# A change to a kernel

A Trainium2 kernel in raw Bass. Each change is traced through the code before it is run; then its result is given, and at the end why.

## The inputs

From the reference program:

~~~python
kernel_name = 'mk_vit_tower_cls_d1_tok_img4096_r4_cd5f4c'
~~~

The reference program's inputs, by name, type and shape:

~~~text
x: float32 [32, 64, 64, 2]
cls_tok: float32 [1, 1, 1024]
L0_tok_A_abslog: float32 [64, 64]
L0_tok_A_phase: float32 [64, 64]
L0_attn_Wq: float32 [1024, 32, 32]
L0_attn_bq: float32 [32, 32]
L0_attn_Wk: float32 [1024, 32, 8]
L0_attn_bk: float32 [32, 8]
L0_attn_Wv: float32 [1024, 32, 8]
L0_attn_bv: float32 [32, 8]
L0_ffn_W: float32 [1024, 1024]
L0_ffn_bias: float32 [1024]
L0_ffn_A: float32 [16, 16, 1024]
L0_ffn_Bf: float32 [16, 1024, 16]
L0_ffn_coeffs: float32 [16]
L0_ffn_scales: float32 [16]
~~~

## The kernel

This version passes the check below. Parts that the changes do not touch are left out, as marked.

~~~python
from contextlib import ExitStack
import concourse.bass as bass
import numpy as np
from concourse import mybir
ALU = mybir.AluOpType
ACT = mybir.ActivationFunctionType
AX_X = mybir.AxisListType.X
F32 = mybir.dt.float32
F32R = mybir.dt.float32r
P = 128
C, H, N, L = 32, 64, 64, 1024
K = L // P
R, S, B = 4, 4, 8
D, G, J = 32, 8, 4
QK = 2 * G * D
QKV = 3 * G * D
ER = 256
GROUPS = 1 + H // R
GV = G + 1
EPS = 1e-5
T_B1, T_B2, T_AR, T_AI, T_ALL = 0, 16, 32, 40, 48
Z_B, Z_A, Z_V, Z_ALL = 0, 16, 24, 32
HALVES = 2
RING = 4
RING = 4
LORA_BANKS = 3
F_LO_POOL = 3
W_PARTS = ["keys and values, 0", "keys and values, 1", "queries"]
WEIGHT_ORDER = [0, 1, 2, 3, 4, *W_PARTS[:2], 5, W_PARTS[2], 6, 7]
F1_FIRST, F1_SECOND, QK_FIRST = 5, 2 * K + 2, 8
C_ID, C_PERM, C_MV, C_MQ, C_MK, C_POW = 0, 128, 256, 260, 264, 268
C_OFF = C_POW + Z_ALL
C_ALL = C_OFF + 1
ROUND = 1.5 * 2.0 ** 23
INV_HI = float(np.floor(2.0 ** 14 / (2 * np.pi)) / 2.0 ** 14)
INV_LO = float(1 / (2 * np.pi) - INV_HI)
TWO_PI = 6.283185
# ... lines 38 to 51 left out
def part_maps():
    m = np.zeros((P, 5, P), np.float32)
    n = np.arange(N)
    for i, ((top, top_sign), (low, low_sign)) in enumerate([
            ((1, -1), (0, 1)), ((0, 1), (0, 1)), ((1, 1), (1, 1)), ((0, 1), (1, -1)), ((1, -1), (0, -1))]):
        m[N * top + n, i, n] = top_sign
        m[N * low + n, i, N + n] = low_sign
    return m
class Chain:
    def __init__(self, eng, sem):
        self.eng, self.sem, self.n, self.past = eng, sem, 0, 0
    def __call__(self, ins):
        self.n += 1
        ins.then_inc(self.sem, 1)
        self.eng.wait_ge(self.sem, self.past + self.n)
    def enter(self, i, per_pass):
        self.past, self.at, self.per_pass = i * per_pass, self.n, per_pass
    def leave(self, passes):
        assert self.n - self.at == self.per_pass, (self.n - self.at, self.per_pass)
        self.n, self.past = self.at + passes * self.per_pass, 0
def tower(nc, x, modes, cls, wq, wkv, bq, bkv, wt, fbias, fa, fb, gates, const, maps, out):
    ctx = ExitStack()
    with ctx:
        sem = lambda name: ctx.enter_context(nc.semaphore(name))
        def sb(name, shape, dt=F32, into=ctx):
            return into.enter_context(nc.sbuf_tensor(name, shape, dt))
# ... lines 78 to 92 left out
        qkv_bias, ffn_bias = sb("qkv_bias", [P, QKV]), sb("ffn_bias", [P, L])
        clst = sb("clst", [P, K])
        stat = sb("stat", [P, 16])
        half = sb("half", [P, 1])
        ident = cst[:, C_ID:C_ID + P]
# ... lines 98 to 101 left out
        T = ctx.enter_context(nc.psum_tensor("T", [P, L], F32))
        Q = ctx.enter_context(nc.psum_tensor("Q", [P, L], F32))
        HT = ctx.enter_context(nc.psum_tensor("HT", [P, L], F32))
        F = ctx.enter_context(nc.psum_tensor("F", [P, L], F32))
        O = F[:, 0:B * R * GV].rearrange("p (b r g) -> p b r g", b=B, r=R)
        OTOK = F[:, 512:768]
        OT = F[:, 768:1024].rearrange("p (q n) -> p q n", q=2)
        scratch = [nc.dram_tensor(f"qk_scratch{i}", (2, G, P, D), F32, kind="Internal").ap()
                   for i in range(2)]
        with ExitStack() as early:
# ... lines 112 to 140 left out
            GD = G * D
            halves = [slice(H // HALVES * i, H // HALVES * (i + 1)) for i in range(HALVES)]
            w_parts = [(slice(0, K // 2), slice(GD, QKV)), (slice(K // 2, K), slice(GD, QKV)), (slice(0, K), slice(0, GD))]
            with nc.Block() as block:
                @block.sync
                def _(sp):
                    for i in range(2):
                        sp.dma_start(mode[N * i:N * i + N, :, :], modes).then_inc(modes_in, 16)
                    sp.dma_start(cst[:, :], const).then_inc(modes_in, 16)
                    sp.dma_start(gate[:, 0:4], gates).then_inc(a_in, 16)
                    sp.dma_start(lora_a[:, :, :], fa.rearrange("(q p) n -> p q n", p=P)).then_inc(a_in, 16)
                    sp.dma_start(lora_b[:, :, :], fb.rearrange("(q p) n -> p q n", p=P)).then_inc(b_in, 16)
                    for i in range(2):
                        ks = slice(K // 2 * i, K // 2 * (i + 1))
                        sp.dma_start(stage[:, ks, :], wt.rearrange("(a k) n -> a k n", k=K)[:, ks, :]).then_inc(wt_in[i], 16)
                    sp.dma_start(part[:, :, :], maps).then_inc(small_in, 16)
                    sp.dma_start(wsum[:, :, GD:], wkv.rearrange("(a k) n -> a k n", k=K)).then_inc(wkv_in, 16)
                    for k in range(K):
                        if k >= RING:
                            sp.wait_ge(wq_summed, k - RING + 1)
                        sp.dma_start(ring[:, k % RING, :], wq.rearrange("(a k) n -> a k n", k=K)[:, k, :]).then_inc(wq_in[k % RING], 16)
                    sp.dma_start(clst[:, :], cls.rearrange("(a k) -> a k", k=K)).then_inc(small_in, 16)
                    sp.dma_start(bq_raw[:, :], bq.partition_broadcast(P)).then_inc(small_in, 16)
                    sp.dma_start(qkv_bias[:, GD:], bkv.partition_broadcast(P)).then_inc(small_in, 16)
                    sp.dma_start(ffn_bias[:, :], fbias.partition_broadcast(P)).then_inc(small_in, 16)
                @block.gpsimd
                def _(pool):
                    g = nc.gpsimd
                    link = Chain(pool, pool0)
                    pool.wait_ge(modes_in, 3 * 16)
                    power = cst[:, C_POW:C_POW + Z_ALL].unsqueeze(1).to_broadcast([P, H // HALVES, Z_ALL])
                    wide = lambda a, hs: a[:, hs].unsqueeze(2).to_broadcast([P, H // HALVES, Z_ALL])
                    pool.wait_ge(phases_ready, 1)
                    for hs in halves:
                        g.tensor_tensor(rest[:, hs, :], wide(small[:, 1, :], hs), power, ALU.mult).then_inc(rest_ready, 1)
# ... lines 176 to 241 left out
                def _(pe):
                    mm = nc.tensor.matmul
                    def experts(k):
                        for o in range(2):
                            for q in range(2):
                                m = mm(banks[k % LORA_BANKS][:, 512 * o:512 * o + 512], lora_a[:, q, P * k:P * k + P],
                                       lora_b[:, q, 512 * o:512 * o + 512], start=(q == 0), stop=False)
                    def less_mean(k):
                        for o in range(2):
                            for n, t in enumerate((ksum_hi, ksum_lo)):
                                m = mm(banks[k % LORA_BANKS][:, 512 * o:512 * o + 512], minus[:, :], t[:, 512 * o:512 * o + 512],
                                       start=False, stop=(n == 1))
                        m.then_inc(lora_done, 1)
                    def to_parts(which, powers):
                        for o in range(2):
                            src = powers(o)
                            m = mm(F[:, 512 * o:512 * o + int(np.prod(src.shape[1:]))], part[:, which[o], :], src, start=True, stop=True)
                        m.then_inc(mapped, 1)
# ... lines 260 to 278 left out
                    for k in range(LORA_BANKS, K):
# ... lines 280 to 282 left out
                        if k == LORA_BANKS:
                            pe.wait_ge(parts_copied, 1)
                            pe.wait_ge(kv_summed, 1)
                            mm(F[:, 0:2 * GD], ones[:, :], kv_sum, start=True, stop=True).then_inc(kv_mean, 1)
                        if k == LORA_BANKS + 1:
                            pe.wait_ge(wq_summed, K)
# ... lines 289 to 292 left out
                def _(dve):
# ... lines 294 to 317 left out
                    for q in range(2):
                        v.tensor_scalar(lora_a[:, q, :], lora_a[:, q, :], gate[:, 4 + q:5 + q], gate[:, q:q + 1],
                                        ALU.subtract, ALU.mult).then_inc(lora_scaled, 1)
                    off = cst[:, C_OFF:C_OFF + 1]
                    power = cst[:, C_POW:C_POW + Z_ALL].unsqueeze(1).to_broadcast([P, H // HALVES, Z_ALL])
                    for i, hs in enumerate(halves):
# ... lines 324 to 329 left out
                        link(v.tensor_scalar(a, t, ROUND, ROUND, ALU.add, ALU.subtract))
                        v.tensor_tensor(a, t, a, ALU.subtract).then_inc(args_ready, 1)
                    dve.wait_ge(wt_in[1], 16)
                    tt(ksum[:, 1, :], stage[:, K // 2, :], stage[:, K // 2 + 1, :], ALU.add)
# ... lines 334 to 343 left out
                    def sum_wq(k):
                        dve.wait_ge(wq_in[k % RING], 16 * (k // RING + 1))
                        v.tensor_reduce(wsum[:, k, 0:GD], ring[:, k % RING, :].rearrange("p (n j) -> p n j", j=J),
                                        AX_X, ALU.add).then_inc(wq_summed, 1)
                    def merge(k):
                        dve.wait_ge(lora_done, k + 1)
                        v.tensor_tensor(stage[:, k, :], stage[:, k, :], banks[k % LORA_BANKS][:, :], ALU.add).then_inc(merged, 1)
                    def f_lo(k):
                        dve.wait_ge(f_hi_done, k + 1)
                        link(v.tensor_tensor(fl[:, k, :], stage[:, k, :], fh[:, k, :].bitcast(F32), ALU.subtract))
                    def centre(i):
                        ks, at = w_parts[i]
                        dve.wait_ge(kv_mean if i < 2 else q_mean, 1)
                        mean = F[:, at.start - GD:at.stop - GD] if i < 2 else F[:, 2 * GD:3 * GD]
                        w = wsum[:, ks, at]
                        v.tensor_tensor(w, w, mean.unsqueeze(1).to_broadcast(list(w.shape)), ALU.subtract).then_inc(centred, 1)
                    for k in range(RING):
                        sum_wq(k)
# ... lines 362 to 390 left out
                    dve.wait_ge(small_in, 5 * 16)
                    v.tensor_reduce(qkv_bias[:, 0:GD], bq_raw[:, :].rearrange("p (n j) -> p n j", j=J), AX_X, ALU.add).then_inc(wq_summed, 1)
                    merge(4)
                    centre(0)
# ... lines 395 to 403 left out
                    link(v.tensor_tensor(wl[:, ks, at], wsum[:, ks, at], wh[:, ks, at].bitcast(F32), ALU.subtract))
                    merge(7)
                    f_lo(6)
                    f_lo(7)
        hh = [sb(f"hh{i}", [P, K, P], F32R) for i in range(2)]
        hl = [sb(f"hl{i}", [P, K, P], F32R) for i in range(2)]
        xc = sb("xc", [P, 2, R * C])
        xr, xi = (xc[:, i, :].rearrange("p (r c) -> p r c", r=R) for i in range(2))
        pm, pt = sb("pm", [P, R, K, C]), sb("pt", [P, R, K, C])
        qm, qt = sb("qm", [P, R, 8, 16]), sb("qt", [P, R, 8, 16])
        htok = [sb(f"htok{i}", [P, K, P]) for i in range(2)]
        yo = sb("yo", [P, L])
        E = sb("E", [P, L])
        ET = sb("ET", [P, B * S, D])
        QA, KB = sb("QA", [P, B, R, D]), sb("KB", [P, B, S, D])
        qkc = sb("qkc", [P, 2, B, D])
        qk, vs, vt = sb("qk", [P, QK]), sb("vs", [P, G * D]), sb("vt", [P, G, 32])
        VB = sb("VB", [P, B * S, R, GV])
        on, ot = sb("on", [P, G, 32]), sb("ot", [P, G * D])
        mx, rden = sb("mx", [P, B * S]), sb("rden", [P, B * R])
        bn = sb("bn", [P, 2, 12])
        var1, rs1, var2, rs2 = (stat[:, i + 4:i + 5] for i in range(4))
        mv1, mv2 = sb("mv1", [P, 2]), sb("mv2", [P, 2])
        names = """x_in term_ready powers_ready q_ready tok_done hi_done lo_done trans_done htok_ready
                 var1_ready rs1_ready qk_done qk_evac v_done vt_ready vb_ready qk_written qk_in
                 kb_ready qb_ready s_done sub_done exp_done et_ready o_done ot_ready ott_done csum_done
                 c_ready hi2_done lo2_done otok_read var2_ready h2b_ready f0_done f1_done y0_done y_ready
                 y_out filled dve_passed sp_passed dve_chain act_chain pool_chain""".split()
        s = {n: sem(n) for n in names}
        LAST = GROUPS - 1
        FIRST, PASSES = 3, (LAST - 4) // 2
        def parts(i):
            if not isinstance(i, int):
                return True, True, True, True
            return i >= 1, 0 <= i <= LAST, i < LAST, i + 1 < LAST
        def at_least(i, n):
            return not isinstance(i, int) or i >= n
        def steps(eng, step, chain=None, per_pass=0):
            for i in range(-1, FIRST):
                step(i, i % 2)
            with eng.Fori(0, PASSES) as n:
                if chain:
                    chain.enter(n, per_pass)
                for m in range(2):
                    step(2 * n + (FIRST + m), (FIRST + m) % 2)
            if chain:
                chain.leave(PASSES)
            for i in range(FIRST + 2 * PASSES, LAST + 2):
                step(i, i % 2)
        with nc.Block() as block:
            @block.sync
            def _(sp):
                def wait(name, count):
                    sp.wait_ge(s[name], count)
                    sp.sem_inc(s["sp_passed"])
                def step(i, u):
                    ffn, attend, load, ahead = parts(i)
                    if ahead:
                        if at_least(i, 0):
                            wait("powers_ready", i + 1)
                            wait("term_ready", i + 1)
                        for half_ in range(2):
                            sp.dma_start(xc[N * half_:N * half_ + N, :, :], x[:, :, bass.ds((i + 1) * (R * C), R * C)]).then_inc(s["x_in"], 16)
                    if ffn:
                        wait("y_ready", i)
                        for r in range(R):
                            if isinstance(i, int) and i == 1:
                                n = C // R
                                sp.dma_start(out[n * r:n * r + n, 0, :], yo[n * r:n * r + n, :]).then_inc(s["y_out"], 16)
                            else:
                                sp.dma_start(out[:, bass.ds((i - 2) * R + (1 + r), 1), :].rearrange("c o n -> c (o n)"),
                                             yo[C * r:C * r + C, :]).then_inc(s["y_out"], 16)
                    if load:
                        wait("qk_evac", i + 2)
                        if at_least(i, 1):
                            wait("qk_in", 16 * i)
                        sp.dma_start(scratch[1 - u].rearrange("i g t d -> t (i g) d"),
                                     qk[:, :].rearrange("p (i d) -> p i d", d=D)).then_inc(s["qk_written"], 16)
                        wait("qk_written", 16 * (i + 2))
                        if at_least(i, 0):
                            wait("qb_ready", i + 1)
                            wait("kb_ready", i + 1)
                        sp.dma_start(qkc[:, :, :, :].rearrange("p i b d -> p i (b d)"),
                                     scratch[1 - u].rearrange("i g (rs b) d -> (g rs) i (b d)", b=B)).then_inc(s["qk_in"], 16)
                steps(sp, step)
                sp.wait_ge(s["y_out"], 64 * GROUPS)
            @block.gpsimd
            def _(pool):
                g = nc.gpsimd
                link = Chain(pool, s["pool_chain"])
                g.tensor_copy(VB[:, :, :, G], mask_v.unsqueeze(1).to_broadcast([P, B * S, R])).then_inc(s["filled"], 1)
                def step(i, u):
                    ffn, attend, load, ahead = parts(i)
                    if ahead:
                        p4 = bass.ds((i + 1) * R, R)
                        pool.wait_ge(s["x_in"], 32 * (i + 2))
                        if at_least(i, 0):
                            pool.wait_ge(s["powers_ready"], i + 1)
                        g.tensor_tensor(pt[:, :, :, :], xi.unsqueeze(2).to_broadcast([P, R, K, C]),
                                        u2[:, p4, :].unsqueeze(3).to_broadcast([P, R, K, C]), ALU.mult).then_inc(s["term_ready"], 1)
                    if attend:
                        pool.wait_ge(s["lo_done"], i + 1)
                        pool.wait_ge(s["hi_done"], i + 1)
                        pool.wait_ge(s["et_ready"], i + 1)
                        g.tensor_tensor(E[:, :], hh[u][:, :, :].bitcast(F32).rearrange("p k n -> p (k n)"),
                                        hl[u][:, :, :].bitcast(F32).rearrange("p k n -> p (k n)"), ALU.add).then_inc(s["csum_done"], 1)
                    if ahead:
                        if at_least(i, 0):
                            pool.wait_ge(s["tok_done"], i + 1)
                        big = lambda at: tab[:, p4, at:at + 8].unsqueeze(3).to_broadcast([P, R, 8, 16])
                        low = lambda at: tab[:, p4, at:at + 16].unsqueeze(2).to_broadcast([P, R, 8, 16])
                        link(g.tensor_tensor(qm[:, :, :, :], big(T_AR), low(T_B1), ALU.mult))
                        link(g.tensor_tensor(qt[:, :, :, :], big(T_AI), low(T_B2), ALU.mult))
                        g.tensor_tensor(qm[:, :, :, :], qm[:, :, :, :], qt[:, :, :, :], ALU.add).then_inc(s["q_ready"], 1)
                        pool.wait_ge(s["q_ready"], i + 2)
                    if load:
                        pool.wait_ge(s["var1_ready"], i + 2)
                        g.tensor_tensor(rs1, var1, half[:, :], ALU.pow).then_inc(s["rs1_ready"], 1)
                        pool.wait_ge(s["qk_in"], 16 * (i + 2))
                        if at_least(i, 0):
                            pool.wait_ge(s["s_done"], i + 1)
                        g.tensor_tensor(QA[:, :, :, :], qkc[:, 0, :, :].unsqueeze(2).to_broadcast([P, B, R, D]),
                                        mask_q.unsqueeze(1).unsqueeze(3).to_broadcast([P, B, R, D]), ALU.mult).then_inc(s["qb_ready"], 1)
                    if attend:
                        pool.wait_ge(s["var2_ready"], i + 1)
                        link(g.tensor_tensor(rs2, var2, half[:, :], ALU.pow))
                        t = htok[u][:, :, :].rearrange("p k a -> p (k a)")
                        g.tensor_tensor(t, t, ffn_bias[:, :], ALU.add).then_inc(s["h2b_ready"], 1)
                steps(pool, step, link, 2 * 3)
            @block.scalar
            def _(act):
                a_ = nc.scalar
                link = Chain(act, s["act_chain"])
                def step(i, u):
                    ffn, attend, load, ahead = parts(i)
                    if attend:
                        act.wait_ge(s["sub_done"], i + 1)
                        a_.activation(E[:, :], E[:, :], ACT.Exp, scale=float(D ** -0.5)).then_inc(s["exp_done"], 1)
                    if load:
                        if at_least(i, 0):
                            act.wait_ge(s["tok_done"], i + 1)
                            m = a_.activation(hh[1 - u][:, :, :].rearrange("p k (r c) -> p r k c", r=R),
                                              T[:, :].rearrange("p (r k c) -> p r k c", r=R, k=K), ACT.Copy)
                        else:
                            m = a_.activation(hh[1 - u][:, :, :], clst[:, :].unsqueeze(2).to_broadcast([P, K, P]), ACT.Copy)
                        m.then_inc(s["hi_done"], 1)
                        act.wait_ge(s["trans_done"], i + 2)
                        if at_least(i, 1):
                            act.wait_ge(s["y_ready"], i)
                        a_.activation(htok[1 - u][:, :, :].rearrange("p k a -> p (k a)"), HT[:, :], ACT.Copy).then_inc(s["htok_ready"], 1)
                    if attend:
                        act.wait_ge(s["c_ready"], i + 1)
                        a_.activation(hh[u][:, :, :].rearrange("p k n -> p (k n)"), E[:, :], ACT.Copy).then_inc(s["hi2_done"], 1)
                    if load:
                        act.wait_ge(s["qk_in"], 16 * (i + 2))
                        if at_least(i, 0):
                            act.wait_ge(s["s_done"], i + 1)
                        for q in range(S):
                            m = a_.activation(KB[:, :, q, :], qkc[:, 1, :, :], ACT.Copy, scale=mask_k[:, q:q + 1])
                            if q < S - 1:
                                link(m)
                        m.then_inc(s["kb_ready"], 1)
                        act.wait_ge(s["vt_ready"], i + 2)
                        act.wait_ge(s["filled"], 1)
                        if at_least(i, 0):
                            act.wait_ge(s["o_done"], i + 1)
                        for r in range(R):
                            m = a_.activation(VB[:, :, r, 0:G], vt[:, :, :].rearrange("p g n -> p n g"), ACT.Copy, scale=mask_v[:, r:r + 1])
# ... lines 572 to 576 left out
            def _(pe):
                mm = nc.tensor.matmul
                def passes(dst, u, hi, lo, cols):
                    of = [(hh[u], k, w) for k in range(K) for w in (hi, lo)] + [(hl[u], k, hi) for k in range(K)]
                    return [lambda n=n, a=a, k=k, w=w: mm(dst, a[:, k, :], w[:, k, cols], start=(n == 0), stop=(n == 3 * K - 1))
                            for n, (a, k, w) in enumerate(of)]
                def run(group):
                    for one in group:
                        m = one()
                    return m
                def step(i, u):
                    ffn, attend, load, ahead = parts(i)
                    if ffn:
                        f0 = passes(F[:, 0:512], 1 - u, fh, fl, slice(0, 512))
                        f1 = passes(F[:, 512:1024], 1 - u, fh, fl, slice(512, 1024))
                        pe.wait_ge(s["hi2_done"], i)
                        run(f0[:2 * K])
                        pe.wait_ge(s["lo2_done"], i)
                        run(f0[2 * K:]).then_inc(s["f0_done"], 1)
                        pe.wait_ge(s["otok_read"], i)
                        run(f1[:F1_FIRST])
                    if attend:
                        pe.wait_ge(s["qb_ready"], i + 1)
                        pe.wait_ge(s["kb_ready"], i + 1)
                        for b in range(B):
                            m = mm(T[:, P * b:P * b + P], QA[:, b, :, :].rearrange("p r d -> p (r d)"),
                                   KB[:, b, :, :].rearrange("p s e -> p (s e)"), start=True, stop=True)
                        m.then_inc(s["s_done"], 1)
                    if ffn:
                        run(f1[F1_FIRST:F1_SECOND])
                    if load and at_least(i, 0):
                        pe.wait_ge(s["powers_ready"], i + 1)
                        pe.wait_ge(s["q_ready"], i + 1)
                        pe.wait_ge(s["sub_done"], i + 1)
                        for r in range(R):
                            m = mm(T[:, 256 * r:256 * r + 256], qm[:, r, :, :].rearrange("p a b -> p (a b)"),
                                   pm[:, r, :, :].rearrange("p k c -> p (k c)"), start=True, stop=True)
                        m.then_inc(s["tok_done"], 1)
                    if ffn:
                        run(f1[F1_SECOND:]).then_inc(s["f1_done"], 1)
                    if load:
                        queries = passes(Q[:, 0:QK], 1 - u, wh, wl, slice(0, QK))
                        pe.wait_ge(s["hi_done"], i + 2)
                        if at_least(i, 0):
                            pe.wait_ge(s["qk_evac"], i + 1)
                        run(queries[:QK_FIRST])
                        pe.wait_ge(s["lo_done"], i + 2)
                        if at_least(i, 0):
                            pe.wait_ge(s["htok_ready"], i + 1)
                        for k in range(K):
                            for n, a in enumerate((hh[1 - u], hl[1 - u])):
                                m = mm(HT[:, P * k:P * k + P], a[:, k, :].bitcast(F32), ident, start=(n == 0), stop=(n == 1), is_transpose=True)
                        m.then_inc(s["trans_done"], 1)
                    if attend:
                        pe.wait_ge(s["et_ready"], i + 1)
                        pe.wait_ge(s["vb_ready"], i + 1)
                        if ffn:
                            pe.wait_ge(s["y0_done"], i)
                        for n in range(B * S):
                            b, q = n // S, n % S
                            m = mm(O[32 * q:32 * q + 32, b, :, :].rearrange("p r g -> p (r g)"),
                                   ET[:, n, :], VB[:, B * q + b, :, :].rearrange("p r g -> p (r g)"), start=True, stop=True)
                        m.then_inc(s["o_done"], 1)
                    if load:
                        run(queries[QK_FIRST:]).then_inc(s["qk_done"], 1)
                    if attend:
                        pe.wait_ge(s["ot_ready"], i + 1)
                        if ffn:
                            pe.wait_ge(s["y_ready"], i)
                        mm(OTOK[:, :], perm, ot[:, :], start=True, stop=True)
                        for q in range(2):
                            m = mm(OT[:, q, :], ot[:, P * q:P * q + P], perm, start=True, stop=True)
                        m.then_inc(s["ott_done"], 1)
                    if load:
                        if at_least(i, 0):
                            pe.wait_ge(s["vt_ready"], i + 1)
                        run(passes(Q[:, QK:QKV], 1 - u, wh, wl, slice(QK, QKV))).then_inc(s["v_done"], 1)
                steps(pe, step)
            @block.vector
            def _(dve):
                v = nc.vector
                link = Chain(dve, s["dve_chain"])
                tt = lambda o, a, b, op: link(v.tensor_tensor(o, a, b, op))
                def signal(ins, name, count):
                    ins.then_inc(s[name], 1)
                    dve.wait_ge(s[name], count)
                def variance(t, stats, mv, var, name, count):
                    for n in range(2):
                        link(v.bn_stats(stats[:, 6 * n:6 * n + 6], t[:, 4 * n:4 * n + 4, :].rearrange("p k a -> p (k a)")))
                    dve.sem_inc(s["dve_passed"])
                    link(v.bn_aggr(mv[:, :], stats))
                    signal(v.tensor_scalar(var, mv[:, 1:2], EPS, None, ALU.add), name, count)
                def step(i, u):
                    ffn, attend, load, ahead = parts(i)
                    def rows(n):
                        at = slice(512 * n, 512 * n + 512)
                        return v.scalar_tensor_tensor(
                            yo[:, at].rearrange("p (a k) -> p a k", k=K), F[:, at].rearrange("p (a k) -> p a k", k=K), rs2,
                            htok[1 - u][:, :, 64 * n:64 * n + 64].rearrange("p k a -> p a k"), ALU.mult, ALU.add)
                    if attend:
                        dve.wait_ge(s["s_done"], i + 1)
                        sc = T[:, :].rearrange("p (n e) -> p n e", e=D)
                        link(v.tensor_reduce(mx[:, :], sc, AX_X, ALU.max))
                        signal(v.tensor_tensor(E[:, :].rearrange("p (n e) -> p n e", e=D), sc,
                                               mx[:, :].unsqueeze(2).to_broadcast([P, B * S, D]), ALU.subtract), "sub_done", i + 1)
                    if ffn:
                        dve.wait_ge(s["f0_done"], i)
                        dve.wait_ge(s["h2b_ready"], i)
                        if at_least(i, 2):
                            dve.wait_ge(s["y_out"], 64 * (i - 1))
                        signal(rows(0), "y0_done", i)
                    if attend:
                        dve.wait_ge(s["exp_done"], i + 1)
                        signal(v.transpose(ET[:, :, :].rearrange("p n d -> p (n d)"), E[:, :]), "et_ready", i + 1)
                    if load and at_least(i, 0):
                        dve.wait_ge(s["tok_done"], i + 1)
                        dve.wait_ge(s["hi_done"], i + 2)
                        if ffn:
                            dve.wait_ge(s["f1_done"], i)
                        spread = lambda t: t[:, :, :].rearrange("p k (r c) -> p r k c", r=R)
                        signal(v.tensor_tensor(spread(hl[1 - u]), T[:, :].rearrange("p (r k c) -> p r k c", r=R, k=K),
                                               spread(hh[1 - u]).bitcast(F32), ALU.subtract), "lo_done", i + 2)
                    elif load:
                        dve.wait_ge(s["hi_done"], 1)
                        signal(v.tensor_tensor(hl[1 - u][:, :, :], clst[:, :].unsqueeze(2).to_broadcast([P, K, P]),
                                               hh[1 - u][:, :, :].bitcast(F32), ALU.subtract), "lo_done", 1)
                    if ffn:
                        dve.wait_ge(s["f1_done"], i)
                        signal(rows(1), "y_ready", i)
                    if ahead:
                        dve.wait_ge(s["x_in"], 32 * (i + 2))
                        if at_least(i, 0):
                            dve.wait_ge(s["tok_done"], i + 1)
                        tt(pm[:, :, :, :], xr.unsqueeze(2).to_broadcast([P, R, K, C]),
                           u1[:, bass.ds((i + 1) * R, R), :].unsqueeze(3).to_broadcast([P, R, K, C]), ALU.mult)
                        dve.wait_ge(s["term_ready"], i + 2)
                        signal(v.tensor_tensor(pm[:, :, :, :], pm[:, :, :, :], pt[:, :, :, :], ALU.add), "powers_ready", i + 2)
                    if load:
                        dve.wait_ge(s["htok_ready"], i + 2)
                        if at_least(i, 0):
                            dve.wait_ge(s["rs1_ready"], i + 1)
                        variance(htok[1 - u], bn[:, 0, :], mv1, var1, "var1_ready", i + 2)
                    if attend:
                        dve.wait_ge(s["o_done"], i + 1)
                        link(v.reciprocal(rden[:, :].rearrange("p (b r) -> p b r", b=B), O[:, :, :, G]))
                        flat = F[:, 0:B * R * GV].rearrange("p (n g) -> p g n", g=GV)[:, 0:G, :]
                        tt(on[:, :, :], flat, rden[:, :].unsqueeze(1).to_broadcast([P, G, 32]), ALU.mult)
                        if at_least(i, 1):
                            dve.wait_ge(s["ott_done"], i)
                        signal(v.transpose(ot[:, :].rearrange("p (q d gh) -> p gh q d", q=2, gh=4),
                                           on[:, :, :].rearrange("p (gh q) n -> p gh q n", q=2)), "ot_ready", i + 1)
                    if load:
                        dve.wait_ge(s["rs1_ready"], i + 2)
                        dve.wait_ge(s["qk_done"], i + 2)
                        if at_least(i, 0):
                            dve.wait_ge(s["qk_written"], 16 * (i + 1))
                        signal(v.scalar_tensor_tensor(qk[:, :], Q[:, 0:QK], rs1, qkv_bias[:, 0:QK], ALU.mult, ALU.add), "qk_evac", i + 2)
                    if attend:
                        dve.wait_ge(s["ott_done"], i + 1)
                        dve.wait_ge(s["csum_done"], i + 1)
                        c = E[:, :].rearrange("p (q m n) -> p q m n", q=2, m=J)
                        signal(v.tensor_tensor(c, c, OT[:, :, :].unsqueeze(2).to_broadcast([P, 2, J, P]), ALU.add), "c_ready", i + 1)
                        t = htok[u]
                        c = t[:, :, :].rearrange("p (q m) a -> p q m a", q=2)
                        signal(v.tensor_tensor(c, c, OTOK.rearrange("p (q a) -> p q a", q=2).unsqueeze(2).to_broadcast([P, 2, J, P]),
                                               ALU.add), "otok_read", i + 1)
                        dve.wait_ge(s["hi2_done"], i + 1)
                        signal(v.tensor_tensor(hl[u][:, :, :].rearrange("p k n -> p (k n)"), E[:, :],
                                               hh[u][:, :, :].bitcast(F32).rearrange("p k n -> p (k n)"), ALU.subtract), "lo2_done", i + 1)
                    if load:
                        dve.wait_ge(s["v_done"], i + 2)
                        link(v.scalar_tensor_tensor(vs[:, :], Q[:, QK:QKV], rs1, qkv_bias[:, QK:QKV], ALU.mult, ALU.add))
                        if at_least(i, 0):
                            dve.wait_ge(s["vb_ready"], i + 1)
                        signal(v.transpose(vt[:, :, :].rearrange("p g n -> p (g n)"), vs[:, :]), "vt_ready", i + 2)
                    if attend:
                        if at_least(i, 1):
                            dve.wait_ge(s["h2b_ready"], i)
                        variance(t, bn[:, 1, :], mv2, var2, "var2_ready", i + 1)
                steps(dve, step, link, 2 * 11)
def kernel(x, cls_tok, L0_tok_A_abslog, L0_tok_A_phase, L0_attn_Wq, L0_attn_bq, L0_attn_Wk, L0_attn_bk,
# ... lines 758 to 760 left out
    def by_group(w):
        w = np.asarray(w)
        w = w.reshape(*w.shape[:-1], G, w.shape[-1] // G)
        w = np.moveaxis(w, -2, -3)
        return w.reshape(*w.shape[:-3], -1)
# ... lines 766 to 784 left out
    ins = [nc.dram_tensor(f"in_{n}", a.shape, mybir.dt.from_np(a.dtype), kind="ExternalInput").ap()
           for n, a in arrays.items()]
    y = nc.dram_tensor("out_rows", (C, H + 1, L), F32, kind="ExternalOutput").ap()
# ... lines 788 to 791 left out
~~~

## The check

Each version is built for the chip and then run in the instruction-level simulator with its race detector on. The run must end, and the outputs must be finite and agree with the reference within bounds. A version can fail by a data race, a semaphore race, a deadlock, NaN or inf, wrong values, a read of memory that it has not written, or a refusal by the build. The simulator fills memory that was never written with NaN and refuses most reads of bytes that still belong to an earlier tile.

## Change 1, to the kernel above

~~~diff
--- before.py
+++ after.py
@@ -407,26 +407,28 @@
                     f_lo(7)
         hh = [sb(f"hh{i}", [P, K, P], F32R) for i in range(2)]
         hl = [sb(f"hl{i}", [P, K, P], F32R) for i in range(2)]
+        hw = [sb(f"hw{i}", [P, K, P]) for i in range(2)]
         xc = sb("xc", [P, 2, R * C])
         xr, xi = (xc[:, i, :].rearrange("p (r c) -> p r c", r=R) for i in range(2))
         pm, pt = sb("pm", [P, R, K, C]), sb("pt", [P, R, K, C])
-        qm, qt = sb("qm", [P, R, 8, 16]), sb("qt", [P, R, 8, 16])
+        qm = sb("qm", [P, R, 8, 16])
+        qt = pt[:, :, :, :].rearrange("p r k c -> p (r k c)")[:, 0:R * P].rearrange("p (r a b) -> p r a b", r=R, a=8)
         htok = [sb(f"htok{i}", [P, K, P]) for i in range(2)]
-        yo = sb("yo", [P, L])
         E = sb("E", [P, L])
         ET = sb("ET", [P, B * S, D])
         QA, KB = sb("QA", [P, B, R, D]), sb("KB", [P, B, S, D])
         qkc = sb("qkc", [P, 2, B, D])
-        qk, vs, vt = sb("qk", [P, QK]), sb("vs", [P, G * D]), sb("vt", [P, G, 32])
+        qk, vt = sb("qk", [P, QK]), sb("vt", [P, G, 32])
         VB = sb("VB", [P, B * S, R, GV])
         on, ot = sb("on", [P, G, 32]), sb("ot", [P, G * D])
+        vs = on[:, :, :].rearrange("p g n -> p (g n)")
         mx, rden = sb("mx", [P, B * S]), sb("rden", [P, B * R])
         bn = sb("bn", [P, 2, 12])
         var1, rs1, var2, rs2 = (stat[:, i + 4:i + 5] for i in range(4))
         mv1, mv2 = sb("mv1", [P, 2]), sb("mv2", [P, 2])
-        names = """x_in term_ready powers_ready q_ready tok_done hi_done lo_done trans_done htok_ready
+        names = """x_in term_ready powers_ready q_ready tok_done hi_done whole_done lo_done trans_done htok_ready
                  var1_ready rs1_ready qk_done qk_evac v_done vt_ready vb_ready qk_written qk_in
-                 kb_ready qb_ready s_done sub_done exp_done et_ready o_done ot_ready ott_done csum_done
+                 kb_ready qb_ready s_done sub_done exp_done et_ready o_done ot_ready ott_done
                  c_ready hi2_done lo2_done otok_read var2_ready h2b_ready f0_done f1_done y0_done y_ready
                  y_out filled dve_passed sp_passed dve_chain act_chain pool_chain""".split()
         s = {n: sem(n) for n in names}
@@ -469,10 +471,10 @@
                         for r in range(R):
                             if isinstance(i, int) and i == 1:
                                 n = C // R
-                                sp.dma_start(out[n * r:n * r + n, 0, :], yo[n * r:n * r + n, :]).then_inc(s["y_out"], 16)
+                                sp.dma_start(out[n * r:n * r + n, 0, :], E[n * r:n * r + n, :]).then_inc(s["y_out"], 16)
                             else:
                                 sp.dma_start(out[:, bass.ds((i - 2) * R + (1 + r), 1), :].rearrange("c o n -> c (o n)"),
-                                             yo[C * r:C * r + C, :]).then_inc(s["y_out"], 16)
+                                             E[C * r:C * r + C, :]).then_inc(s["y_out"], 16)
                     if load:
                         wait("qk_evac", i + 2)
                         if at_least(i, 1):
@@ -501,24 +503,20 @@
                             pool.wait_ge(s["powers_ready"], i + 1)
                         g.tensor_tensor(pt[:, :, :, :], xi.unsqueeze(2).to_broadcast([P, R, K, C]),
                                         u2[:, p4, :].unsqueeze(3).to_broadcast([P, R, K, C]), ALU.mult).then_inc(s["term_ready"], 1)
-                    if attend:
-                        pool.wait_ge(s["lo_done"], i + 1)
-                        pool.wait_ge(s["hi_done"], i + 1)
-                        pool.wait_ge(s["et_ready"], i + 1)
-                        g.tensor_tensor(E[:, :], hh[u][:, :, :].bitcast(F32).rearrange("p k n -> p (k n)"),
-                                        hl[u][:, :, :].bitcast(F32).rearrange("p k n -> p (k n)"), ALU.add).then_inc(s["csum_done"], 1)
+                    if load:
+                        pool.wait_ge(s["var1_ready"], i + 2)
+                        g.tensor_tensor(rs1, var1, half[:, :], ALU.pow).then_inc(s["rs1_ready"], 1)
                     if ahead:
                         if at_least(i, 0):
                             pool.wait_ge(s["tok_done"], i + 1)
+                        pool.wait_ge(s["powers_ready"], i + 2)
                         big = lambda at: tab[:, p4, at:at + 8].unsqueeze(3).to_broadcast([P, R, 8, 16])
                         low = lambda at: tab[:, p4, at:at + 16].unsqueeze(2).to_broadcast([P, R, 8, 16])
                         link(g.tensor_tensor(qm[:, :, :, :], big(T_AR), low(T_B1), ALU.mult))
-                        link(g.tensor_tensor(qt[:, :, :, :], big(T_AI), low(T_B2), ALU.mult))
-                        g.tensor_tensor(qm[:, :, :, :], qm[:, :, :, :], qt[:, :, :, :], ALU.add).then_inc(s["q_ready"], 1)
+                        link(g.tensor_tensor(qt, big(T_AI), low(T_B2), ALU.mult))
+                        g.tensor_tensor(qm[:, :, :, :], qm[:, :, :, :], qt, ALU.add).then_inc(s["q_ready"], 1)
                         pool.wait_ge(s["q_ready"], i + 2)
                     if load:
-                        pool.wait_ge(s["var1_ready"], i + 2)
-                        g.tensor_tensor(rs1, var1, half[:, :], ALU.pow).then_inc(s["rs1_ready"], 1)
                         pool.wait_ge(s["qk_in"], 16 * (i + 2))
                         if at_least(i, 0):
                             pool.wait_ge(s["s_done"], i + 1)
@@ -542,18 +540,22 @@
                     if load:
                         if at_least(i, 0):
                             act.wait_ge(s["tok_done"], i + 1)
-                            m = a_.activation(hh[1 - u][:, :, :].rearrange("p k (r c) -> p r k c", r=R),
-                                              T[:, :].rearrange("p (r k c) -> p r k c", r=R, k=K), ACT.Copy)
+                            spread = lambda t: t[:, :, :].rearrange("p k (r c) -> p r k c", r=R)
+                            src = T[:, :].rearrange("p (r k c) -> p r k c", r=R, k=K)
                         else:
-                            m = a_.activation(hh[1 - u][:, :, :], clst[:, :].unsqueeze(2).to_broadcast([P, K, P]), ACT.Copy)
-                        m.then_inc(s["hi_done"], 1)
+                            spread = lambda t: t[:, :, :]
+                            src = clst[:, :].unsqueeze(2).to_broadcast([P, K, P])
+                        a_.activation(spread(hh[1 - u]), src, ACT.Copy).then_inc(s["hi_done"], 1)
+                        if at_least(i, 1):
+                            act.wait_ge(s["lo2_done"], i)
+                        a_.activation(spread(hw[1 - u]), src, ACT.Copy).then_inc(s["whole_done"], 1)
                         act.wait_ge(s["trans_done"], i + 2)
                         if at_least(i, 1):
                             act.wait_ge(s["y_ready"], i)
                         a_.activation(htok[1 - u][:, :, :].rearrange("p k a -> p (k a)"), HT[:, :], ACT.Copy).then_inc(s["htok_ready"], 1)
                     if attend:
                         act.wait_ge(s["c_ready"], i + 1)
-                        a_.activation(hh[u][:, :, :].rearrange("p k n -> p (k n)"), E[:, :], ACT.Copy).then_inc(s["hi2_done"], 1)
+                        a_.activation(hh[u][:, :, :], hw[u][:, :, :], ACT.Copy).then_inc(s["hi2_done"], 1)
                     if load:
                         act.wait_ge(s["qk_in"], 16 * (i + 2))
                         if at_least(i, 0):
@@ -620,12 +622,11 @@
                         if at_least(i, 0):
                             pe.wait_ge(s["qk_evac"], i + 1)
                         run(queries[:QK_FIRST])
-                        pe.wait_ge(s["lo_done"], i + 2)
+                        pe.wait_ge(s["whole_done"], i + 2)
                         if at_least(i, 0):
                             pe.wait_ge(s["htok_ready"], i + 1)
                         for k in range(K):
-                            for n, a in enumerate((hh[1 - u], hl[1 - u])):
-                                m = mm(HT[:, P * k:P * k + P], a[:, k, :].bitcast(F32), ident, start=(n == 0), stop=(n == 1), is_transpose=True)
+                            m = nc.tensor.transpose(HT[:, P * k:P * k + P], hw[1 - u][:, k, :], ident)
                         m.then_inc(s["trans_done"], 1)
                     if attend:
                         pe.wait_ge(s["et_ready"], i + 1)
@@ -638,7 +639,9 @@
                                    ET[:, n, :], VB[:, B * q + b, :, :].rearrange("p r g -> p (r g)"), start=True, stop=True)
                         m.then_inc(s["o_done"], 1)
                     if load:
-                        run(queries[QK_FIRST:]).then_inc(s["qk_done"], 1)
+                        run(queries[QK_FIRST:2 * K])
+                        pe.wait_ge(s["lo_done"], i + 2)
+                        run(queries[2 * K:]).then_inc(s["qk_done"], 1)
                     if attend:
                         pe.wait_ge(s["ot_ready"], i + 1)
                         if ffn:
@@ -671,20 +674,16 @@
                     def rows(n):
                         at = slice(512 * n, 512 * n + 512)
                         return v.scalar_tensor_tensor(
-                            yo[:, at].rearrange("p (a k) -> p a k", k=K), F[:, at].rearrange("p (a k) -> p a k", k=K), rs2,
+                            E[:, at].rearrange("p (a k) -> p a k", k=K), F[:, at].rearrange("p (a k) -> p a k", k=K), rs2,
                             htok[1 - u][:, :, 64 * n:64 * n + 64].rearrange("p k a -> p a k"), ALU.mult, ALU.add)
+                    if at_least(i, 2):
+                        dve.wait_ge(s["y_out"], 64 * (i - 1))
                     if attend:
                         dve.wait_ge(s["s_done"], i + 1)
                         sc = T[:, :].rearrange("p (n e) -> p n e", e=D)
                         link(v.tensor_reduce(mx[:, :], sc, AX_X, ALU.max))
                         signal(v.tensor_tensor(E[:, :].rearrange("p (n e) -> p n e", e=D), sc,
                                                mx[:, :].unsqueeze(2).to_broadcast([P, B * S, D]), ALU.subtract), "sub_done", i + 1)
-                    if ffn:
-                        dve.wait_ge(s["f0_done"], i)
-                        dve.wait_ge(s["h2b_ready"], i)
-                        if at_least(i, 2):
-                            dve.wait_ge(s["y_out"], 64 * (i - 1))
-                        signal(rows(0), "y0_done", i)
                     if attend:
                         dve.wait_ge(s["exp_done"], i + 1)
                         signal(v.transpose(ET[:, :, :].rearrange("p n d -> p (n d)"), E[:, :]), "et_ready", i + 1)
@@ -701,6 +700,9 @@
                         signal(v.tensor_tensor(hl[1 - u][:, :, :], clst[:, :].unsqueeze(2).to_broadcast([P, K, P]),
                                                hh[1 - u][:, :, :].bitcast(F32), ALU.subtract), "lo_done", 1)
                     if ffn:
+                        dve.wait_ge(s["f0_done"], i)
+                        dve.wait_ge(s["h2b_ready"], i)
+                        signal(rows(0), "y0_done", i)
                         dve.wait_ge(s["f1_done"], i)
                         signal(rows(1), "y_ready", i)
                     if ahead:
@@ -733,22 +735,20 @@
                         signal(v.scalar_tensor_tensor(qk[:, :], Q[:, 0:QK], rs1, qkv_bias[:, 0:QK], ALU.mult, ALU.add), "qk_evac", i + 2)
                     if attend:
                         dve.wait_ge(s["ott_done"], i + 1)
-                        dve.wait_ge(s["csum_done"], i + 1)
-                        c = E[:, :].rearrange("p (q m n) -> p q m n", q=2, m=J)
+                        c = hw[u][:, :, :].rearrange("p (q m) n -> p q m n", q=2)
                         signal(v.tensor_tensor(c, c, OT[:, :, :].unsqueeze(2).to_broadcast([P, 2, J, P]), ALU.add), "c_ready", i + 1)
                         t = htok[u]
                         c = t[:, :, :].rearrange("p (q m) a -> p q m a", q=2)
                         signal(v.tensor_tensor(c, c, OTOK.rearrange("p (q a) -> p q a", q=2).unsqueeze(2).to_broadcast([P, 2, J, P]),
                                                ALU.add), "otok_read", i + 1)
                         dve.wait_ge(s["hi2_done"], i + 1)
-                        signal(v.tensor_tensor(hl[u][:, :, :].rearrange("p k n -> p (k n)"), E[:, :],
-                                               hh[u][:, :, :].bitcast(F32).rearrange("p k n -> p (k n)"), ALU.subtract), "lo2_done", i + 1)
+                        signal(v.tensor_tensor(hl[u][:, :, :], hw[u][:, :, :], hh[u][:, :, :].bitcast(F32), ALU.subtract), "lo2_done", i + 1)
                     if load:
                         dve.wait_ge(s["v_done"], i + 2)
-                        link(v.scalar_tensor_tensor(vs[:, :], Q[:, QK:QKV], rs1, qkv_bias[:, QK:QKV], ALU.mult, ALU.add))
+                        link(v.scalar_tensor_tensor(vs, Q[:, QK:QKV], rs1, qkv_bias[:, QK:QKV], ALU.mult, ALU.add))
                         if at_least(i, 0):
                             dve.wait_ge(s["vb_ready"], i + 1)
-                        signal(v.transpose(vt[:, :, :].rearrange("p g n -> p (g n)"), vs[:, :]), "vt_ready", i + 2)
+                        signal(v.transpose(vt[:, :, :].rearrange("p g n -> p (g n)"), vs), "vt_ready", i + 2)
                     if attend:
                         if at_least(i, 1):
                             dve.wait_ge(s["h2b_ready"], i)
~~~

### Trace

1. Hunks in order.
- Allocation: adds `hw[0..1]` ([P, 8, 128] fp32); `qt` becomes the first 512 elements of `pt`; `yo` removed; `vs` becomes a view of `on`; semaphore `whole_done` added, `csum_done` removed.
- SP: output DMAs read `E` instead of `yo`.
- Pool: the `E = hh + hl` block removed with its waits `lo_done`, `hi_done`, `et_ready`; the `rs1` pow moved ahead of the `qm`/`qt` block; new wait `powers_ready >= i + 2`.
- ACT: second copy of `T` (or `clst`) into `hw[1 - u]`, incrementing `whole_done`; `hi2_done` copy reads `hw[u]`.
- PE: transposes read `hw[1 - u]` after `whole_done`; wait `lo_done` moved before `queries[2 * K:]`.
- DVE: `rows` write `E`; wait `y_out` moved to the top of the step; `rows(0)` moved next to `rows(1)`; the attention sum goes into `hw[u]`; `vs[:, :]` becomes `vs`.

2. Loop bounds. GROUPS = 17, LAST = 16, PASSES = 6. Steps are -1..2, then 3..14 in the loop, then 15, 16, 17. `load` holds for i < 16, `ahead` for i < 15, `attend` for 0..16, `ffn` for i >= 1. Linked instructions per step stay at 3 on Pool (`qm`, `qt`, `rs2`), since the removed block had no link. The DVE count is unchanged at 11.

3. New reader of `T`. ACT reads `T` twice per load step: `a_.activation(spread(hh[1 - u]), src, ACT.Copy).then_inc(s["hi_done"], 1)`, then, after `act.wait_ge(s["lo2_done"], i)`, `a_.activation(spread(hw[1 - u]), src, ACT.Copy).then_inc(s["whole_done"], 1)`. For i >= 0, `src` is all of `T`: 1024 fp32, 4 KiB per partition, two banks, all four quadrants.

DVE also reads `T` in the same step: `dve.wait_ge(s["tok_done"], i + 1)`, `dve.wait_ge(s["hi_done"], i + 2)`, `dve.wait_ge(s["f1_done"], i)` if `ffn`, then `v.tensor_tensor(spread(hl[1 - u]), T[:, :]..., spread(hh[1 - u]).bitcast(F32), ALU.subtract)` signalling `lo_done`.

Is the second ACT read ordered against this DVE read? Step 0, u = 0: ACT passes `tok_done >= 1`, copies to `hh[1]`, and `hi_done` goes to 2. `at_least(0, 1)` is false, so the copy `T -> hw[1]` follows with no wait. DVE has passed `et_ready` = 1 and waits `hi_done >= 2`; `ffn` is false, so it reads `T` as soon as the first copy completes. ACT never waits on `lo_done`, and DVE never waits on `whole_done` before this read. Both reads are released by the same event.

Step 7: ACT waits `lo2_done >= 7`, signalled by DVE in step 6, which ACT's position does not tie to DVE's step-7 read. DVE waits `hi_done >= 9` and `f1_done >= 7`, neither of which implies `whole_done >= 9`: PE increments `f1_done` before it waits on `whole_done`. Step 15, the last load, has the same shape.

In the passing code the only ACT read of `T` was the one that incremented `hi_done`, so DVE's wait separated the two engines. The Trainium skill, page "PSUM — Partial Sum Buffer", states that two engines on the same bank and quadrant at once collide, a ScalarE read with a VectorE read included, with an error raised and wrong data read. Finding: an unordered ACT read and DVE read of the banks of `T`, from step 0 on.

4. Other accesses to `T`. PE writes scores in step i + 1 after `kb_ready >= i + 2`, which ACT increments later in step i, and PE itself waited `whole_done >= i + 2` in step i before the transposes. The write is therefore behind the new read. It is behind DVE's read through `pe.wait_ge(s["lo_done"], i + 2)` in step i. The token matmuls precede both ACT reads through `tok_done`. Closed.

5. `hw`. First write: ACT step -1, u = 1, `hw[0]` from `clst`. PE reads it after `whole_done >= 1`. DVE updates `hw[u]` in step i after `ott_done >= i + 1`; PE's transposes of that buffer ran in step i - 1 and incremented `trans_done`, which ACT waited for before `htok_ready`, which DVE waited for in step i - 1 (`htok_ready >= i + 1`). ACT reads after `c_ready`. The rewrite of `hw[1 - u]` in step i waits `lo2_done >= i`, the last DVE read in step i - 1; ACT's own `hi2_done` read precedes that through `dve.wait_ge(s["hi2_done"], ...)`. This buffer is ordered throughout.

6. `E` as output buffer. In step i DVE writes scores (`sub_done`), ACT applies Exp, DVE transposes after `exp_done` with a self-wait on `et_ready`, then `rows(0)` and `rows(1)` overwrite `E`. SP reads after `y_ready >= i`, adding 64 to `y_out`. DVE step 2 waits `y_out >= 64`, the DMAs of step 1; step 17 waits 1024, those of step 16. Step 1 has no earlier DMA. The next DMAs need `y_ready >= i`, which comes after the wait, so the count is not met by other increments. No later write of `E` remains in the step, because the sum moved to `hw`.

7. `qt` inside `pt`. Pool writes `qt` after `powers_ready >= i + 2`, the DVE add that last reads `pt`. Pool's next write of `pt` comes after its own `q_ready >= i + 2` wait. Shape: 512 elements as [4, 8, 16]. Both directions have their wait.

8. `vs` on `on`. Both are 256 fp32 and DVE only. `on` is read by the transpose signalled `ot_ready` with a self-wait; `vs` is written linked, and read by the transpose signalled `vt_ready` before the next step writes `on`. Sound.

9. Deadlock from the moved `rs1`. Pool step i: `pt`, wait `var1_ready >= i + 2`, `rs1`, then `qm`. DVE reaches `var1_ready` through `term_ready` (already given), `htok_ready >= i + 2` and `rs1_ready >= i + 1`. `htok_ready` needs `trans_done`, `y_ready >= i`; PE needs `q_ready >= i + 1` from Pool step i - 1 and `whole_done`. `y0_done` needs `h2b_ready >= i` from Pool step i - 1. `lo_done` is signalled before `rows`, so PE's moved wait is met. No cycle appears.

10. Moved `lo_done` wait. `queries[0:16]` read `hh`, `queries[16:24]` read `hl`; the wait sits before index 16. The write of `hl[u]` at `lo2_done` follows the step i - 1 query and value matmuls through `ott_done >= i + 1` and DVE's `v_done` wait.

11. Operands and space. The transposes are fp32 in SBUF to fp32 in PSUM, 128 columns each, each within a bank and none accumulating. SBUF: +8 KiB for `hw`, -4 KiB `yo`, -2 KiB `qt`, -1 KiB `vs`, net +1 KiB; the total cannot be formed because allocation lines are left out.

12. Weighing. The aliases, `hw` and `E` close on printed waits, and no deadlock is found. The fault left is step 3: ACT's copy `T -> hw[1 - u]` and DVE's read of `T` for `hl[1 - u]` share both banks with nothing between them, on every load step from 0, released together in step 0. The forecast is a PSUM bank conflict reported as a data race; a pass would need the detector to allow two readers on one bank.

Verdict before the run: it fails with a data race (chance of passing: 14 in 100).

### Result

The version failed with a data race.

~~~text
PsumBankConflict: PSUM bank conflict (core 0): DVE READ(T) and the earlier Activation READ(T) both use PSUM bank 0, partitions 0-31, and nothing orders them: the earlier instruction is Activation instruction #34 and engine DVE is only synchronized with Activation instructions through #33.
Prior Instruction I-977 : ACT Activation out=[dt.float32@hw1_set:[[1024, 128], [32, 4], [128, 8], [1, 32]]] in=[dt.float32@T_set:[[1024, 128], [1, 1024]], 0, 1, 0] func=ActivationFunctionType.Copy  update:S[whole_done]++1
Current Instruction I-2439 : DVE TensorTensor wait:S[hi_done]>=2 out=[dt.float32r@hl1_set:[[1024, 128], [32, 4], [128, 8], [1, 32]]] in=[dt.float32@T_set:[[1024, 128], [1, 1024]], dt.float32@hh1_set:[[1024, 128], [32, 4], [128, 8], [1, 32]]] op=AluOpType.subtract  update:S[lo_done]++1
~~~

## Trying a fix

Step 3 found this fault. Activation #34 (I-977) is its unordered pair's `T -> hw1` copy, incrementing `whole_done`; I-2439 is the DVE subtract into `hl1`. Its `hi_done >= 2` wait reaches only Activation #33, the `hh1` copy. A `whole_done` wait before the subtract is missing.

~~~diff
--- before.py
+++ after.py
@@ -691,4 +691,5 @@
                         dve.wait_ge(s["tok_done"], i + 1)
                         dve.wait_ge(s["hi_done"], i + 2)
+                        dve.wait_ge(s["whole_done"], i + 2)
                         if ffn:
                             dve.wait_ge(s["f1_done"], i)
~~~

ACT increments `whole_done` once per load step, so `i + 2` counts the second copy of `T`. That copy waits only on `tok_done` and DVE's previous `lo2_done`, so no cycle forms. The next increment needs `tok_done`, behind DVE's next `sub_done`, hence after this wait. Both buffers and the moved waits recount cleanly. The remaining risk is a second fault, hidden so far, in the aliases of `pt`, `on` and `E`, or in left-out lines. Chance of passing: 87 in 100.

The patched version passed the check.

The pass confirms that `dve.wait_ge(s["whole_done"], i + 2)` orders the pair in the simulator; the patched version was not run on a chip. It cures the fault and keeps the whole change, giving up the overlap of the two reads of `T`. ScalarE could instead wait `lo_done >= i + 2` before its second copy, untested. The forecast's "waits only on" is too narrow: `act.wait_ge(s["sub_done"], i + 1)` also stands ahead from step 0.

## Why change 1 failed

The deciding rule comes from the Trainium skill, "PSUM — Partial Sum Buffer": two engines must not use one bank and quadrant at once, even when both only read. Before the change, ScalarE read `T` once, in the copy that incremented `hi_done`, so VectorE's wait was enough.

A chip would be harmed too: by that page, overlapping reads raise a collision error and mostly return wrong data, here into `hw` or `hl` (not run on a chip).

The trace in hindsight. Step 3 decided it, and it holds. The first result settles the doubt of step 12: the detector refuses two unordered readers on one bank. It also settles that the buffers fit, which step 11 could not total from left-out lines, since the build accepted the kernel. "None accumulating" in step 11 rested on the unprinted defaults of `nc.tensor.transpose`. The patched version leaves the aliases of steps 6 to 8 as the change made them, and it passed in the simulator.

To carry over. When a change adds a ScalarE or VectorE read of a PSUM tensor, list every other engine's access to the same banks and quadrants, reads included, and check that each pair is ordered one way or the other, and that a wait meant to put the other access after the new read covers the new read itself and not only an earlier one.
